# A change to a kernel

A Trainium2 kernel in raw Bass. Each change is traced through the code before it is run; then its result is given, and at the end why.

## The inputs

From the reference program:

~~~python
kernel_name = 'mk_gnn_ffn_d1_gnn_r8_1ee2d4'
~~~

The reference program's inputs, by name, type and shape:

~~~text
x: float32 [1250, 512]
src: int32 [41250]
dst: int32 [41250]
L0_gnn_wc: float32 [512, 512]
L0_gnn_wn: float32 [512, 512]
L0_gnn_bias: float32 [512]
L0_ffn_Wr: float32 [512, 8]
L0_ffn_br: float32 [8]
L0_ffn_W1: float32 [8, 512, 512]
L0_ffn_b1: float32 [8, 512]
L0_ffn_W2: float32 [8, 512, 512]
L0_ffn_b2: float32 [8, 512]
~~~

## The kernel

This version passes the check below. Parts that the changes do not touch are left out, as marked.

~~~python
import numpy as np
import concourse.bass as bass
from concourse import mybir
from contextlib import ExitStack
P = 128
H = 512
KC = H // P
N = 1250
E_EDGES = 41250
NEXP = 8
NT = -(-N // P)
LAST = N - (NT - 1) * P
NS = NT * P
# ... lines 14 to 22 left out
QN = 32
QB = P // QN
QC = QN * SB
ROW = H + 2
TOKT = (N - NEXP) // P + NEXP
SLOTS = TOKT * P
PAD_SRC, PAD_DST = 16384, 8192
N_PAD_EDGES = ETP * P - E_EDGES
EPS = 1e-5
# ... lines 32 to 39 stand in the diff
ACT_TILES_0 = [r for r in range(TPC) if r % 8]
BASE = [P * r // TPC - MARGIN for r in range(TPC)]
# ... lines 42 to 58 left out
T_EARLY = T_BASE + P
T_TRI = T_BASE + ETP
# ... lines 61 to 70 stand in the diff
    p = np.arange(P)
    t[:, T_ID:T_ID + P] = np.eye(P)
    t[:, T_TRI:T_TRI + P] = p[:, None] < p[None, :]
    t[:, T_IOTA:T_BASE] = np.arange(WC, dtype=np.float16).view(np.float32)
    t[:, T_SMALL:T_PAD] = np.arange(TOKT)
# ... lines 76 to 89 stand in the diff
    if not isinstance(n, int) or n > 0:
        eng.wait_ge(sem, n)
class Chain:
    def __init__(self, eng, sem, base=0):
        self.eng, self.sem, self.base, self.n = eng, sem, base, 0
    def mark(self, ins):
        self.n += 1
        ins.then_inc(self.sem, 1)
        return self.n
    def need(self, n):
        self.eng.wait_ge(self.sem, self.base + n)
    def link(self, ins):
        self.need(self.mark(ins))
def build(nc, x, src, dst, wc, wn, bias, Wr, br, W1, b1, W2, b2, tab, out):
    f32, bf16, f16, i32 = mybir.dt.float32, mybir.dt.bfloat16, mybir.dt.float16, mybir.dt.int32
    f32r = mybir.dt.float32r
    ALU, ACT, AX = mybir.AluOpType, mybir.ActivationFunctionType, mybir.AxisListType.X
# ... lines 107 to 109 left out
    with ctx:
        def sb(name, shape, dt):
            return ctx.enter_context(nc.sbuf_tensor(name, shape, dt))
# ... lines 113 to 141 left out
        X = xrow[:, :].rearrange("p (i c) -> p i c", i=NT)
        xT = sb("xT", [P, KC * P], f32)
        y_out = xrow[:, 0:H]
        b2_b = xrow[:, NT * ROW - NEXP * H:]
        hid = sb("hid", [P, H], f32)[:, :]
        xn = sb("xn", [P, H], f32)
        bias_b = sb("bias_b", [P, H], f32)
# ... lines 149 to 162 stand in the diff
        onesb = sb("onesb", [P, P], bf16)
        onesf = sb("onesf", [P, P], f32)
        r0 = W1_LATE * KC * H
        raw = w1_sb[:, r0:r0 + 2 * 3 * P].bitcast(i32).rearrange("p (a c) -> p a c", a=2)
# ... lines 167 to 184 left out
        rcount = sb("rcount", [P, 1], f32)
        stat2 = sb("stat2", [P, 6], f32)
# ... lines 187 to 203 stand in the diff
        tiles_to = sb("tiles_to", [P, NEXP], f32)
        first_slot = sb("first_slot", [P, NEXP], f32)
        past = carve(TOKT * NEXP).rearrange("p (j e) -> p j e", j=TOKT)
        exp_f = sb("exp_f", [P, TOKT], f32)
        exp_i = sb("exp_i", [P, TOKT], i32)
        exp_hot = carve(TOKT * NEXP).rearrange("p (j e) -> p j e", j=TOKT)
        b1_sel = sb("b1_sel", [P, TOKT, KC], f32)
        b1_col = sb("b1_col", [P, KC], f32)
# ... lines 212 to 223 stand in the diff
        bankT = pb("bankT", [P, H])
# ... lines 225 to 238 stand in the diff
            b1col_ready""".split()
        S = {n: sem(n) for n in names}
        x_loaded = [sem(f"x_loaded{i}") for i in range(NT)]
        wn_loaded = [sem(f"wn_loaded{c}") for c in range(KC)]
        edges_loaded = [sem(f"edges_loaded{c}") for c in range(3)]
        rows_got = [sem(f"rows_got{j}") for j in range(AHEAD)]
        def s(name):
            return S[name]
# ... lines 247 to 250 left out
        def _(sp):
# ... lines 252 to 256 left out
            def load_last_edges():
                full = (E_EDGES - 2 * P * P) // P
                at = (2 * P + full) * P
# ... lines 260 to 297 left out
            with sp.Else():
                sp.wait_ge(s("lhs_ready"), 3)
                sp.dma_start(wide_iota, tab[:, T_COLS:]).then_inc(s("wide_loaded"), 16)
                def store_beta(i):
                    sp.wait_ge(s("beta_whole"), i + 1)
                    sp.dma_start(beta_rows[bass.ds(i * P, P), :], whole_beta).then_inc(s("beta_stored"), 16)
# ... lines 304 to 308 left out
            for e in range(W2_LATE):
                if e == W2_LATE - 1:
                    sp.wait_ge(rows_got[AHEAD - 1], 16)
                sp.dma_start(w2v[:, e], W2[e].rearrange("(k p) n -> p k n", p=P)).then_inc(s("w2_loaded"), 16)
# ... lines 313 to 316 left out
        def _(pool):
            pool.memset(eps[:, :], EPS).then_inc(s("consts_ready"), 1)
# ... lines 319 to 330 stand in the diff
            last_node, last_beta = pool.to_reg(N - 1), pool.to_reg(NS - 1)
            pool.wait_ge(s("small_loaded"), 64)
            pool.wait_ge(s("alpha_added"), NT)
            with pool.Fori(0, NT) as i:
                pool.tensor_tensor(X[:, bass.ds(i, 1), 0:H].squeeze(1), X[:, bass.ds(i, 1), 0:H].squeeze(1),
                                   bias_b[:, :], ALU.add).then_inc(s("bias_added"), 1)
# ... lines 337 to 340 left out
            with pool.Else():
                pool.wait_ge(s("beta_stored"), 16 * NT)
                pool.wait_ge(s("slow_lists"), 2)
                def gather(t, h):
                    wait_for(pool, s("edge_summed"), t + h * ETP)
                    pool.tensor_copy(gather_col[:, :], gather_at[:, bass.ds(t, 1)]).then_inc(s("col_ready"), 1)
# ... lines 347 to 352 left out
                for h in range(2):
                    gather(0, h)
# ... lines 355 to 364 stand in the diff
                pool.indirect_dma_start(rows[:, j, :], None, node_rows,
                                        bass.IndirectOffsetOnAxis(ap=node_i[:, j:j + 1], axis=0),
# ... lines 367 to 378 left out
        def _(act):
            def bank_evac(c, q):
                nc.scalar.activation(chunk[:, :, q * QN:(q + 1) * QN],
                                     bankA[q][:, 0:QC].rearrange("p (d s) -> p s d", s=SB), ACT.Copy,
                                     accum_out=bank_sums[:, bass.ds(c * QB + q, 1)]).then_inc(s("bank_out"), 1)
# ... lines 384 to 412 left out
            def body(i, first=False, final=False):
                def bank(q):
# ... lines 415 to 472 left out
            def second_norm(i):
                act.wait_ge(s("var2_ready"), i + 1)
# ... lines 475 to 501 stand in the diff
            def xs_evac(j):
                act.wait_ge(s("xs_turned"), j + 1)
                nc.scalar.copy(xT[:, :], bankT[:, :]).then_inc(s("xs_out"), 1)
# ... lines 505 to 517 left out
        def _(dve):
# ... lines 519 to 525 left out
            def edge_parts(c0, c1):
                for c in range(c0, c1):
                    dve.wait_ge(edges_loaded[c], 16 * (4 if c == 2 else 2))
                at = slice(c0 * P, c1 * P)
                V.tensor_scalar(lane_i[:, at], raw[:, 0, at], P - 1, None, ALU.bitwise_and)
                return ch.mark(V.tensor_scalar(block_i[:, at], raw[:, 0, at], 7, None, ALU.arith_shift_right))
            def edge_floats(c0, c1, parts):
                ch.need(parts)
                at = slice(c0 * P, c1 * P)
                V.tensor_scalar(rawf[:, 0, at], lane_i[:, at], 0.5, None, ALU.add)
                V.scalar_tensor_tensor(rawf[:, 1, at], raw[:, 1, at], float(SB), block_i[:, at], ALU.mult,
                                       ALU.add).then_inc(s("edges_float"), 1)
            def keys(c0, c1):
                dve.wait_ge(s("edges_turned"), c1)
                end = min(c1 * P, ETP)
                if c0 == 0:
                    V.tensor_tensor(key[:, 0:P], bankC[:, 0:P], tabs[:, T_BASE:T_EARLY],
                                    ALU.subtract).then_inc(s("keys_out"), 1)
                else:
                    V.tensor_copy(key[:, P:ETP], bankC[:, 0:ETP - P]).then_inc(s("keys_out"), 1)
# ... lines 546 to 552 stand in the diff
            parts = edge_parts(0, 1)
            dve.wait_ge(s("std_ready"), 1)
            V.reciprocal(rstd[:, :], std[:, :]).then_inc(s("rstd_ready"), 1)
            dve.wait_ge(s("rstd_ready"), 1)
            V.tensor_scalar(xn[:, :], X[:, 0, 0:H], mv[:, 0:1], rstd[:, :], ALU.subtract,
                            ALU.mult).then_inc(s("xn_ready"), 1)
            edge_floats(0, 1, parts)
            dve.wait_ge(s("tables_loaded"), 16)
# ... lines 561 to 563 left out
            def add_alpha(i):
                dve.wait_ge(s("alpha_done"), i + 1)
                V.tensor_tensor(X[:, bass.ds(i, 1), 0:H].squeeze(1), X[:, bass.ds(i, 1), 0:H].squeeze(1),
                                bankC[:, :], ALU.add).then_inc(s("alpha_added"), 1)
            def body(i, first=False, second=False, final=False):
                on_act = ACT_TILES_0 if first else ACT_TILES
                late = 4 if first else 0
# ... lines 571 to 627 left out
            dve.wait_ge(s("bank_out"), NT * QB)
            ch.link(V.tensor_reduce(count[:, :], bank_sums[:, :], AX, ALU.max))
            V.tensor_scalar(checks[:, 1:2], count[:, :], float(ADJ_EXACT), None, ALU.is_ge).then_inc(s("sums_checked"), 1)
            dve.wait_ge(s("checks_summed"), 1)
            ch.link(V.tensor_reduce(flag_f[:, :], bankB[:, 0:2], AX, ALU.add))
            V.tensor_scalar(flag_i[:, :], flag_f[:, :], float(N_PAD_EDGES), None, ALU.subtract).then_inc(s("flag_ready"), 1)
            dve.wait_ge(s("b1_turned"), 1)
            V.tensor_copy(b1T[:, :], bankC[:, 0:NEXP * KC]).then_inc(s("b1_ready"), 1)
            def second_norm(i, ch):
                ch.link(V.bn_stats(stat2[:, :], part[:, :]))
                V.tensor_copy(taker[:, 0:1], stat2[:, 0:1])
                V.bn_aggr(mv2[:, 0:2], stat2[:, :]).then_inc(s("var2_ready"), 1)
                dve.wait_ge(s("std2_ready"), i + 1)
                ch.link(V.reciprocal(mv2[:, 1:2], std2[:, :]))
# ... lines 642 to 647 stand in the diff
                def graph_out(i, par):
                    c = Chain(dve, s("dve_fast"), i * 4)
                    Xi = X[:, bass.ds(i, 1), 0:H].squeeze(1)
                    dve.wait_ge(s("counts_done"), i + 1)
                    c.link(V.tensor_tensor(count[:, :], bankA[2 + par][:, 0:1], padding[:, bass.ds(i, 1)], ALU.add))
                    c.link(V.reciprocal(rcount[:, :], count[:, :]))
                    dve.wait_ge(s("sums_done"), i + 1)
                    wait_for(dve, s("x1_kept"), i)
                    dve.wait_ge(s("bias_added"), i + 1)
                    V.scalar_tensor_tensor(part[:, :], bankA[par][:, :], rcount[:, 0:1], Xi, ALU.mult, ALU.add).then_inc(s("x1_ready"), 1)
                    dve.wait_ge(s("x1_ready"), i + 1)
                    second_norm(i, c)
# ... lines 660 to 668 stand in the diff
                    wait_for(dve, s("beta_stored"), i * 16)
                    V.tensor_tensor(whole_beta, beta[:, 0, bass.ds(i, 1), :].squeeze(1),
                                    beta[:, 1, bass.ds(i, 1), :].squeeze(1), ALU.add).then_inc(s("beta_whole"), 1)
# ... lines 672 to 683 left out
                V.tensor_scalar(gather_at, dst_f, float(NS - 1), None, ALU.min).then_inc(s("slow_lists"), 1)
                dve.wait_ge(s("wide_loaded"), 16)
                for h in range(2):
# ... lines 687 to 697 left out
                    sums = [bankA[0], bankA[1], bankA[2], bankA[3], bankT]
                    for b in range(HB):
# ... lines 700 to 703 left out
                        V.scalar_tensor_tensor(X[:, i, 0:H], sums[b][:, :], rcount[:, 0:1], X[:, i, 0:H],
                                               ALU.mult, ALU.add).then_inc(s("slow_x1"), 1)
                dve.wait_ge(s("slow_x1"), NT)
                def block_norm(i):
                    wait_for(dve, s("x1_kept"), i)
                    wait_for(dve, s("xn2_ready"), i)
                    V.tensor_copy(part[:, :], X[:, bass.ds(i, 1), 0:H].squeeze(1)).then_inc(s("x1_ready"), 1)
# ... lines 711 to 766 stand in the diff
                                    tiles_to[:, :].unsqueeze(1).broadcast_to(ft), ALU.is_ge))
            ch.link(V.tensor_reduce(exp_f[:, :], past[:, :, :], AX, ALU.add))
            ch.link(V.tensor_scalar(exp_f[:, :], exp_f[:, :], float(NEXP - 1), None, ALU.min))
            V.tensor_copy(exp_i[:, :], exp_f[:, :]).then_inc(s("experts_ready"), 1)
            ch.link(V.tensor_tensor(exp_hot[:, :, :], iota8.unsqueeze(1).broadcast_to(ft),
                                    exp_f[:, :].unsqueeze(2).broadcast_to(ft), ALU.is_equal))
            dve.wait_ge(s("b1_ready"), 1)
# ... lines 774 to 780 left out
            def xs_norm(j):
                wait_for(dve, s("xs_turned"), j)
                r = rows[:, bass.ds(j, 1), :].squeeze(1)
                V.tensor_scalar(xn[:, :], r[:, 0:H], r[:, H:H + 1], r[:, H + 1:H + 2], ALU.subtract,
                                ALU.mult).then_inc(s("xs_ready"), 1)
            def h_evac(j):
                dve.wait_ge(s("h_done"), j + 1)
                V.tensor_copy(hid, bankB[:, :]).then_inc(s("h_out"), 1)
                wait_for(dve, s("hT_ready"), j)
                V.tensor_copy(b1_col[:, :], b1_sel[:, bass.ds(j, 1), :].squeeze(1)).then_inc(s("b1col_ready"), 1)
            def add_b2(j):
                e = dve.value_load(exp_i[0:1, bass.ds(j, 1)], min_val=0, max_val=NEXP - 1)
                r = rows[:, bass.ds(j, 1), 0:H].squeeze(1)
                V.scalar_tensor_tensor(r, b2_b[:, bass.ds(e * H, H)], gate_s[:, bass.ds(j, 1)], r, ALU.mult,
                                       ALU.add).then_inc(s("b2_added"), 1)
            def result(j):
# ... lines 797 to 799 left out
                r = rows[:, bass.ds(j, 1), :].squeeze(1)
# ... lines 801 to 813 stand in the diff
            dve.wait_ge(s("at_slots"), 2)
# ... lines 815 to 820 stand in the diff
                if first:
# ... lines 822 to 834 left out
            result(TOKT - 1)
# ... lines 836 to 844 stand in the diff
                if c0:
# ... lines 846 to 851 left out
            def turn(c, k):
                pe.wait_ge(s("bank_out"), (c + 1) * QB)
                wait_for(pe, s("turned_out"), c * ROUNDS + k)
                for b in range(k * TURN, min((k + 1) * TURN, SB)):
                    at = (b - k * TURN) * P
                    last = mm(bankR[:, at:at + P], chunk[:, b, :], diff[:, :], start=True, stop=True)
                last.then_inc(s("turned"), 1)
            def tiles(i, g, first, final):
                pe.wait_ge(s("hot_ready"), i * NG + (g + 1))
                pe.wait_ge(s("stairs_ready"), i * NG + (g + 1))
                for r in range(g * GRP, (g + 1) * GRP):
                    for c, q, k0, n, col in segments(r):
# ... lines 864 to 866 left out
                        if start:
                            if c == 1:
                                pe.wait_ge(s("bank_out"), i * QB + (q + 1))
                            elif not first:
                                pe.wait_ge(s("bank_out"), i * QB + (q + 1 - QB))
                        last = mm(bankA[q][:, col:col + n], ring[:, r, 0:P], ring[:, r, P + k0:P + k0 + n],
                                  start=start, stop=True, skip_group_check=True)
                last.then_inc(s("tiles_done"), 1)
# ... lines 875 to 881 stand in the diff
                    last = nc.tensor.transpose(bankT[:, c * P:(c + 1) * P], xn[:, c * P:(c + 1) * P], ident)
# ... lines 883 to 889 stand in the diff
                pe.wait_ge(s("xT_ready"), i + 1)
# ... lines 891 to 944 left out
            mm(bankB[:, 0:2], onesf[:, :], checks[:, :], start=True, stop=True).then_inc(s("checks_summed"), 1)
# ... lines 946 to 951 left out
            def second_turn(i):
                pe.wait_ge(s("xn2_ready"), i + 1)
                for c in range(KC):
                    last = nc.tensor.transpose(bankT[:, c * P:(c + 1) * P], xn[:, c * P:(c + 1) * P], ident)
# ... lines 956 to 970 stand in the diff
                    last.then_inc(s("counts_done"), 1)
# ... lines 972 to 990 stand in the diff
                    pe.wait_ge(s("got_rows"), (t + 1) * 16)
                    pe.wait_ge(s("wide_ready"), t + 1)
                    for b in range(HB):
                        hot_b = wide_hot[:, b * P:(b + 1) * P]
                        mm(acc[b][:, :], hot_b, got_row, start=first, stop=True, skip_group_check=True)
                        last = mm(bankB[:, b:b + 1], hot_b, onesf[:, 0:1], start=first and b == 0, stop=True,
                                  skip_group_check=True)
                    last.then_inc(s("edge_summed"), 1)
                for h in range(2):
                    if h:
                        pe.wait_ge(s("slow_x1"), HB)
                    edge(h * ETP, first=True)
# ... lines 1003 to 1032 stand in the diff
                    last = nc.tensor.transpose(bankT[:, c * P:(c + 1) * P], xn[:, c * P:(c + 1) * P], ident)
                last.then_inc(s("xs_turned"), 1)
# ... lines 1035 to 1056 left out
            pe.wait_ge(s("experts_ready"), 1)
            xs_turn(0)
            pe.wait_ge(s("w1_loaded"), 16 * NEXP)
# ... lines 1060 to 1066 stand in the diff
            pe.wait_ge(s("w2_loaded"), 16 * NEXP)
            down(0)
# ... lines 1069 to 1096 left out
~~~

## The check

Each version is built for the chip and then run in the instruction-level simulator with its race detector on. The run must end, and the outputs must be finite and agree with the reference within bounds. A version can fail by a data race, a semaphore race, a deadlock, NaN or inf, wrong values, a read of memory that it has not written, or a refusal by the build. The simulator fills memory that was never written with NaN and refuses most reads of bytes that still belong to an earlier tile.

## Change 1, to the kernel above

~~~diff
--- before.py
+++ after.py
@@ -32,8 +32,9 @@
 HB = NT // 2
 TURN = 4
 ROUNDS = -(-SB // TURN)
-NPAY = 6
-POOL_HOTS = 3
+NPAY = 4
+EARLY = NT - 4
+GATE_SCALE = 8192.0
 AHEAD = 4
 ADJ_EXACT = 2048
 ACT_TILES = [r for r in range(TPC) if (r + 1) * 20 // TPC > r * 20 // TPC]
@@ -61,10 +62,11 @@
 T_SMALL = T_TRI + P
 T_PAD = T_SMALL + TOKT
 T_PAY = T_PAD + NT
-T_PLACE = T_PAY + NT * NPAY
+T_PLACE = T_PAY + 2 * NT
 T_DIFF = T_PLACE + NT * NEXP
 T_TRI8 = T_DIFF + P
-T_COLS = T_TRI8 + NEXP * NEXP
+T_PICK = T_TRI8 + NEXP * NEXP
+T_COLS = T_PICK + NEXP
 T_WIDE = HB * P
 def tables():
     t = np.zeros((P, T_COLS + T_WIDE), np.float32)
@@ -76,14 +78,14 @@
     t[:, T_BASE:T_BASE + ETP] = [SB * (P * i + b) for i in range(NT) for b in BASE]
     tok = P * np.arange(NT)[None, :] + p[:, None]
     t[:, T_PAD:T_PAD + NT] = tok >= N
-    pay = np.zeros((P, NT, NPAY))
-    pay[:, :, 0], pay[:, :, 1], pay[:, :, 2] = (tok - tok % P) * (tok < N), p[:, None] * (tok < N), tok < N
-    t[:, T_PAY:T_PAY + NT * NPAY] = pay.reshape(P, -1)
+    t[:, T_PAY:T_PAY + NT] = (tok + 1) * (tok < N)
+    t[:, T_PAY + NT:T_PLACE] = (tok < N) * GATE_SCALE
     t[:, T_PLACE:T_DIFF] = (np.arange(NEXP) + NEXP - 1 + 8 * NEXP * (tok >= N)[:, :, None]).reshape(P, -1)
     d = np.eye(P) / 2 - np.eye(P, k=-1) / 2
     d[0, P - 1] = 0.5
     t[:, T_DIFF:T_DIFF + P] = d
-    t[:, T_TRI8:T_COLS] = np.tril(np.ones((NEXP, NEXP)), -1).reshape(-1)
+    t[:, T_TRI8:T_PICK] = np.tril(np.ones((NEXP, NEXP)), -1).reshape(-1)
+    t[:, T_PICK:T_COLS] = p[:, None] % QN == np.arange(NEXP)
     t[:, T_COLS:] = np.arange(T_WIDE)
     return t
 def wait_for(eng, sem, n):
@@ -149,14 +151,15 @@
         part = sb("part", [P, H], f32)
         hidT = part[:, :]
         chunk = sb("chunk", [P, SB, P], f16)
-        lane_hot = chunk[:, :, :].bitcast(bf16)
+        lane_hot = chunk[:, :, :]
         tabs = sb("tabs", [P, T_COLS], f32)
         ident = tabs[:, T_ID:T_ID + P]
         iota8 = tabs[:, T_SMALL:T_SMALL + NEXP]
         iota_tiles = tabs[:, T_SMALL:T_PAD]
         iota16 = tabs[:, T_IOTA:T_BASE].bitcast(f16)
         not_top = tabs[:, T_PLACE:T_PLACE + NT * NEXP].rearrange("p (i e) -> p i e", i=NT)
-        tri8 = tabs[:, T_TRI8:T_COLS].rearrange("p (e f) -> p e f", e=NEXP)
+        tri8 = tabs[:, T_TRI8:T_PICK].rearrange("p (e f) -> p e f", e=NEXP)
+        pick = tabs[:, T_PICK:T_COLS]
         padding = tabs[:, T_PAD:T_PAD + NT]
         diff = sb("diff", [P, P], f16)
         trib = sb("trib", [P, P], bf16)
@@ -187,17 +190,20 @@
         mv2 = sb("mv2", [P, 2], f32)
         std2 = sb("std2", [P, 1], f32)
         gather_col = sb("gather_col", [P, 1], i32)
-        wr_sb = sb("wr_sb", [P, KC, NEXP], f32)
+        wr_sb = sb("wr_sb", [P, KC, QN], f32)
+        parts_sb = sb("parts_sb", [P, P], f32)
         br_b = sb("br_b", [P, NEXP], f32)
         b1_rows = sb("b1_rows", [NEXP * KC, P], f32)
         b1T = sb("b1T", [P, NEXP * KC], f32)
-        used = [TOKT * ROW]
+        used = [max(TOKT * ROW, NT * NS // 2 + 2 * NT * P)]
         def carve(n):
             used[0] += n
             assert used[0] <= NT * NS // 2 + 2 * KC * H
             return mid[:, used[0] - n:used[0]]
         logit, eqmax, shifted, expo, place = (carve(NT * NEXP).rearrange("p (i e) -> p i e", i=NT) for _ in range(5))
         hot = sb("hot", [P, NT, NEXP], bf16)
+        hot_sum = sb("hot_sum", [P, NT, NEXP], bf16)
+        token_scale = tabs[:, T_PAY + NT:T_PLACE]
         top, best, esum, slot_f = (sb(n, [P, NT], f32) for n in ("top", "best", "esum", "slot_f"))
         tiles_i = sb("tiles_i", [P, NEXP], i32)
         before = sb("before", [P, NEXP, NEXP], f32)
@@ -212,12 +218,14 @@
         row_at = sb("row_at", [P, 1], i32)
         gate = sb("gate", [P, NT], f32)
         gate_rest = sb("gate_rest", [P, NT], f32)
-        pay = sb("pay", [P, NT, NPAY], bf16)
-        slot_tile, slot_lane_f = sb("slot_tile", [P, NT], i32), sb("slot_lane_f", [P, NT], f32)
+        pay = sb("pay", [P, NT, NPAY], f16)
+        rank_tile, slot_lane = sb("rank_tile", [P, NT], i32), sb("slot_lane", [P, NT, 2], f16)
+        slot_tile = sb("slot_tile", [P, NT], f32)
         tile_hot = carve(NT * TOKT).rearrange("p (i j) -> p i j", i=NT)
-        sent = carve(NT * NPAY * TOKT // 2).bitcast(bf16).rearrange("p (i v j) -> p i v j", i=NT, v=NPAY)
+        sent = carve(NT * NPAY * TOKT // 2).bitcast(f16).rearrange("p (i v j) -> p i v j", i=NT, v=NPAY)
         got = carve(3 * TOKT).rearrange("p (v j) -> p v j", v=3)
         out_f = sb("out_f", [P, TOKT], f32)
+        empty = sb("empty", [P, TOKT], f32)
         node_i, out_i = sb("node_i", [P, TOKT], i32), sb("out_i", [P, TOKT], i32)
         gate_s = sb("gate_s", [P, TOKT], f32)
         bankA = [pb(f"bankA{q}", [P, H]) for q in range(QB)]
@@ -225,14 +233,14 @@
         bankB = pb("bankB", [P, H])
         bankC = pb("bankC", [P, H])
         bankR = pb("bankR", [P, H])
-        names = """pads_loaded tables_loaded more_tables small_loaded wc_loaded w1_loaded w2_loaded pad_rows_zero
+        names = """pads_loaded tables_loaded more_tables small_loaded wc_loaded w1_loaded w2_loaded pad_rows_zero wr_zero
             edge_pads_set lists_checked casts_ready consts_ready edges_float edges_turned lanes_out keys_out
             stats_ready
             var_ready std_ready rstd_ready xn_ready bias_added xT_turned xT_ready beta_done beta_hi
             beta_rest lhs_ready alpha_done alpha_added hot_ready tiles_done bank_out turned turned_out
             sums_checked checks_summed flag_ready dve_pre took took_slow counts_done sums_done x1_ready
-            x1_kept dve_fast dve_slow var2_ready std2_ready xn2_ready xn2_turned xT2_ready logits_done
-            shift_ready exp_ready chosen ranked dve_route slots_ready lanes_ready experts_ready b1_ready
+            x1_kept dve_fast dve_slow var2_ready std2_ready xn2_ready xn2_turned xT2_ready parts_done parts_out logits_done
+            shift_ready exp_ready chosen hot_summed ranked routed dve_route lanes_ready experts_ready b1_ready
             b1_turned b2_loaded b2_added stairs_ready rows_kept rows_stored later_rows sent_ready at_slots
             nodes_ready xs_ready xs_turned xs_out h_done h_out h_turned hT_ready y_done y_ready y_stored
             beta_whole beta_stored wide_loaded slow_lists dve_lists col_ready got_rows wide_ready edge_summed slow_x1
@@ -319,12 +327,14 @@
             pool.memset(onesb[:, :], 1.0).then_inc(s("consts_ready"), 1)
             pool.memset(raw[:, 0, 2 * P:3 * P], PAD_SRC)
             pool.memset(raw[:, 1, 2 * P:3 * P], PAD_DST).then_inc(s("edge_pads_set"), 1)
+            pool.memset(wr_sb[:, :, :], 0.0).then_inc(s("wr_zero"), 1)
             pool.memset(onesf[:, :], 1.0).then_inc(s("consts_ready"), 1)
             pool.wait_ge(s("wc_loaded"), 16)
             pool.dma_start(tabs[:, T_EARLY:T_COLS], tab[:, T_EARLY:T_COLS]).then_inc(s("more_tables"), 16)
             pool.dma_start(bias_b[:, :], bias.partition_broadcast(P)).then_inc(s("small_loaded"), 16)
             pool.dma_start(br_b[:, :], br.partition_broadcast(P)).then_inc(s("small_loaded"), 16)
-            pool.dma_start(wr_sb[:, :, :], Wr.rearrange("(k p) n -> p k n", p=P)).then_inc(s("small_loaded"), 16)
+            pool.wait_ge(s("wr_zero"), 1)
+            pool.dma_start(wr_sb[:, :, 0:NEXP], Wr.rearrange("(k p) n -> p k n", p=P)).then_inc(s("small_loaded"), 16)
             pool.dma_start(b1_rows[:, :], b1.rearrange("e (c p) -> (e c) p", p=P)).then_inc(s("small_loaded"), 16)
             def take_wait(took, col):
                 pool.tensor_tensor(taker[:, col:col + 1], eps[:, :], eps[:, :], ALU.add).then_inc(took, 1)
@@ -355,10 +365,6 @@
                     with pool.Fori(1, ETP) as t:
                         gather(t, h)
             pool.nop()
-            pool.wait_ge(s("slots_ready"), 1)
-            for i in range(POOL_HOTS):
-                last = pool.tensor_scalar(lane_hot[:, i, :], iota16[:, 0:P], slot_lane_f[:, i:i + 1], None, ALU.is_equal)
-            last.then_inc(s("lanes_ready"), 1)
             pool.wait_ge(s("rows_stored"), 16 * NT)
             pool.wait_ge(s("nodes_ready"), 1)
             for j in range(TOKT):
@@ -475,27 +481,36 @@
                 nc.scalar.activation(std2[:, :], mv2[:, 1:2], ACT.Sqrt, bias=eps[:, 0:1]).then_inc(s("std2_ready"), 1)
                 nc.scalar.copy(X[:, bass.ds(i, 1), 0:H].squeeze(1), part[:, :]).then_inc(s("x1_kept"), 1)
                 act.wait_ge(s("xn2_turned"), i + 1)
+                wait_for(act, s("parts_done"), i)
+                nc.scalar.copy(xT[:, :], bankT[:, :]).then_inc(s("xT2_ready"), 1)
+            def parts_copy(i):
+                act.wait_ge(s("parts_done"), i + 1)
                 wait_for(act, s("logits_done"), i)
-                nc.scalar.copy(xT[:, :], bankT[:, :]).then_inc(s("xT2_ready"), 1)
+                nc.scalar.copy(parts_sb[:, :], bankR[:, 0:P]).then_inc(s("parts_out"), 1)
             act.wait_ge(s("flag_ready"), 1)
             slow = act.value_load(flag_i[0:1, 0:1], min_val=0, max_val=1 << 30)
             with act.If(slow == 0):
-                def block_out(i, par, final=False):
+                def block_out(i, par, first=False, final=False):
                     if not final:
                         act.wait_ge(s("sums_done"), i + 1)
                         widen(i + 2, par)
+                    if not first:
+                        parts_copy(i - 1)
                     second_norm(i)
-                block_out(0, 0)
+                block_out(0, 0, first=True)
                 block_out(1, 1)
                 with act.Fori(1, NT // 2 - 1) as m:
                     for par in range(2):
                         block_out(m * 2 + par, par)
                 block_out(NT - 2, 0, final=True)
                 block_out(NT - 1, 1, final=True)
+                parts_copy(NT - 1)
             with act.Else():
                 second_norm(0)
+                parts_copy(0)
                 with act.Fori(1, NT) as i:
                     second_norm(i)
+                    parts_copy(i)
             act.nop()
             act.wait_ge(s("shift_ready"), 1)
             nc.scalar.activation(expo[:, :, :], shifted[:, :, :], ACT.Exp).then_inc(s("exp_ready"), 1)
@@ -546,7 +561,8 @@
             def rest_of_tables():
                 dve.wait_ge(s("more_tables"), 16)
                 V.tensor_copy(trib[:, :], tabs[:, T_TRI:T_TRI + P])
-                V.tensor_copy(pay[:, :, :], tabs[:, T_PAY:T_PAY + NT * NPAY].rearrange("p (i v) -> p i v", i=NT))
+                V.tensor_copy(pay[:, :, 0], tabs[:, T_PAY:T_PAY + NT])
+                V.memset(hot_sum[:, 0, :], 0.0).then_inc(s("hot_summed"), 1)
                 V.tensor_copy(diff[:, :], tabs[:, T_DIFF:T_DIFF + P]).then_inc(s("casts_ready"), 1)
                 V.tensor_tensor(key[:, P:ETP], key[:, P:ETP], tabs[:, T_EARLY:T_TRI],
                                 ALU.subtract).then_inc(s("keys_out"), 1)
@@ -642,6 +658,52 @@
                 wait_for(dve, s("xn2_turned"), i)
                 V.tensor_scalar(xn[:, :], part[:, :], mv2[:, 0:1], mv2[:, 1:2], ALU.subtract, ALU.mult).then_inc(s("xn2_ready"), 1)
                 V.tensor_copy(X[:, bass.ds(i, 1), H:H + 2].squeeze(1), mv2[:, :]).then_inc(s("rows_kept"), 1)
+            def choose(i):
+                c = Chain(dve, s("routed"), i * 5)
+                of = bass.ds(i, 1)
+                dve.wait_ge(s("logits_done"), i + 1)
+                mine = logit[:, of, :].squeeze(1)
+                c.link(V.tensor_tensor(mine, bankB[:, bass.ds(i * NEXP, NEXP)], br_b[:, :], ALU.add))
+                c.link(V.tensor_reduce(top[:, of], mine, AX, ALU.max))
+                at_top = eqmax[:, of, :].squeeze(1)
+                c.link(V.tensor_scalar(at_top, mine, top[:, of], None, ALU.is_equal))
+                c.link(V.scalar_tensor_tensor(place[:, of, :].squeeze(1), at_top, -float(NEXP - 1),
+                                              not_top[:, of, :].squeeze(1), ALU.mult, ALU.add))
+                c.link(V.tensor_reduce(best[:, of], place[:, of, :].squeeze(1), AX, ALU.min))
+                V.tensor_scalar(hot[:, of, :].squeeze(1), iota8, best[:, of], None, ALU.is_equal).then_inc(s("chosen"), 1)
+            def add_hot(i):
+                dve.wait_ge(s("chosen"), i + 1)
+                dve.wait_ge(s("hot_summed"), i + 1)
+                V.tensor_tensor(hot_sum[:, bass.ds(i + 1, 1), :].squeeze(1), hot_sum[:, bass.ds(i, 1), :].squeeze(1),
+                                hot[:, bass.ds(i, 1), :].squeeze(1), ALU.add).then_inc(s("hot_summed"), 1)
+            ch = Chain(dve, s("dve_route"))
+            full = [P, NT, NEXP]
+            def over_exp(ap):
+                return ap.unsqueeze(2).broadcast_to(full)
+            ranks = bankC[:, 0:NT * NEXP].rearrange("p (i e) -> p i e", e=NEXP)
+            def rank_of(i0, i1):
+                picked = ch.mark(V.tensor_tensor(past[:, i0:i1, :], ranks[:, i0:i1, :], hot[:, i0:i1, :], ALU.mult))
+                ch.need(picked)
+                return ch.mark(V.tensor_reduce(slot_f[:, i0:i1], past[:, i0:i1, :], AX, ALU.add))
+            def tile_of(i0, i1):
+                return ch.mark(V.tensor_scalar(rank_tile[:, i0:i1], slot_f[:, i0:i1], P / 2 - 0.5, 1.0 / P, ALU.subtract,
+                                               ALU.mult))
+            def lane_of(i0, i1):
+                two = [P, i1 - i0, 2]
+                return ch.mark(V.scalar_tensor_tensor(slot_lane[:, i0:i1, :],
+                                                      rank_tile[:, i0:i1].unsqueeze(2).broadcast_to(two), -float(P),
+                                                      slot_f[:, i0:i1].unsqueeze(2).broadcast_to(two), ALU.mult, ALU.add))
+            def lane_hots(i0, i1):
+                n = i1 - i0
+                pairs = [P, n, P // 2, 2]
+                return V.tensor_tensor(lane_hot[:, i0:i1, :].rearrange("p i (h t) -> p i h t", t=2),
+                                       iota16[:, 0:P].rearrange("p (h t) -> p h t", t=2).unsqueeze(1).broadcast_to(pairs),
+                                       slot_lane[:, i0:i1, :].unsqueeze(2).broadcast_to(pairs), ALU.is_equal)
+            def early_lanes(i0, i1):
+                ch.need(rank_of(i0, i1))
+                ch.need(tile_of(i0, i1))
+                ch.need(lane_of(i0, i1))
+                lane_hots(i0, i1).then_inc(s("lanes_ready"), 1)
             dve.wait_ge(s("flag_ready"), 1)
             slow = dve.value_load(flag_i[0:1, 0:1], min_val=0, max_val=1 << 30)
             with dve.If(slow == 0):
@@ -660,9 +722,18 @@
                     assert c.n == 4
                 graph_out(0, 0)
                 graph_out(1, 1)
-                with dve.Fori(1, NT // 2) as m:
+                with dve.Fori(1, NT // 2 - 1) as m:
                     for par in range(2):
+                        choose(m * 2 + (par - 2))
+                        add_hot(m * 2 + (par - 2))
                         graph_out(m * 2 + par, par)
+                for i in range(NT - 2, NT):
+                    if i == NT - 2:
+                        dve.wait_ge(s("ranked"), EARLY)
+                        early_lanes(0, EARLY)
+                    choose(i - 2)
+                    add_hot(i - 2)
+                    graph_out(i, i % 2)
             with dve.Else():
                 dve.wait_ge(s("lhs_ready"), 3)
                 def rejoin(i):
@@ -711,56 +782,53 @@
                     dve.wait_ge(s("x1_ready"), i + 1)
                     second_norm(i, Chain(dve, s("dve_slow"), 4 * HB + i * 2))
                 block_norm(0)
-                with dve.Fori(1, NT) as i:
+                with dve.Fori(1, NT - 1) as i:
                     block_norm(i)
+                    choose(i - 1)
+                    add_hot(i - 1)
+                block_norm(NT - 1)
+                dve.wait_ge(s("ranked"), NT - 2)
+                ch.n = 0
+                early_lanes(0, EARLY)
             dve.nop()
-            ch = Chain(dve, s("dve_route"))
-            dve.wait_ge(s("logits_done"), NT)
-            full = [P, NT, NEXP]
-            def over_exp(ap):
-                return ap.unsqueeze(2).broadcast_to(full)
-            def over_tiles(ap):
-                return ap.unsqueeze(1).broadcast_to(full)
-            logits = bankB[:, 0:NT * NEXP].rearrange("p (i e) -> p i e", e=NEXP)
-            ch.link(V.tensor_tensor(logit[:, :, :], logits, over_tiles(br_b[:, :]), ALU.add))
-            ch.link(V.tensor_reduce(top[:, :], logit[:, :, :], AX, ALU.max))
+            choose(NT - 2)
+            add_hot(NT - 2)
+            dve.wait_ge(s("ranked"), NT - 1)
+            early_lanes(EARLY, NT - 1)
+            choose(NT - 1)
             V.tensor_tensor(shifted[:, :, :], logit[:, :, :], over_exp(top[:, :]), ALU.subtract).then_inc(s("shift_ready"), 1)
-            ch.link(V.tensor_tensor(eqmax[:, :, :], logit[:, :, :], over_exp(top[:, :]), ALU.is_equal))
-            ch.link(V.scalar_tensor_tensor(place[:, :, :], eqmax[:, :, :], -float(NEXP - 1), not_top, ALU.mult, ALU.add))
-            ch.link(V.tensor_reduce(best[:, :], place[:, :, :], AX, ALU.min))
-            V.tensor_tensor(hot[:, :, :], over_tiles(iota8), over_exp(best[:, :]), ALU.is_equal).then_inc(s("chosen"), 1)
-            dve.wait_ge(s("exp_ready"), 1)
-            ch.link(V.tensor_reduce(esum[:, :], expo[:, :, :], AX, ALU.add))
-            ch.link(V.reciprocal(gate[:, :], esum[:, :]))
-            ch.link(V.tensor_tensor(gate[:, :], gate[:, :], pay[:, :, 2], ALU.mult))
-            dve.wait_ge(s("ranked"), 1)
-            ch.link(V.tensor_scalar(tiles_i[:, :], bankC[:, P:P + NEXP], P / 2 - 0.5, 1.0 / P, ALU.add, ALU.mult))
-            ch.link(V.tensor_tensor(before[:, :, :], tri8, tiles_i[:, :].unsqueeze(1).broadcast_to([P, NEXP, NEXP]), ALU.mult))
-            ch.link(V.tensor_reduce(first_slot[:, :], before[:, :, :], AX, ALU.add))
-            ch.link(V.scalar_tensor_tensor(place[:, :, :], over_tiles(first_slot[:, :]), float(P),
-                                           bankC[:, 0:NT * NEXP].rearrange("p (i e) -> p i e", e=NEXP), ALU.mult, ALU.add))
-            ch.link(V.tensor_tensor(place[:, :, :], place[:, :, :], hot[:, :, :], ALU.mult))
-            ch.link(V.tensor_reduce(slot_f[:, :], place[:, :, :], AX, ALU.add))
-            ch.link(V.tensor_scalar(slot_tile[:, :], slot_f[:, :], P / 2 - 0.5, 1.0 / P, ALU.subtract, ALU.mult))
-            V.scalar_tensor_tensor(slot_lane_f[:, :], slot_tile[:, :], -float(P), slot_f[:, :], ALU.mult,
-                                   ALU.add).then_inc(s("slots_ready"), 1)
-            dve.wait_ge(s("slots_ready"), 1)
+            dve.wait_ge(s("ranked"), NT)
+            tiled = ch.mark(V.tensor_scalar(tiles_i[:, :], bankC[:, P:P + NEXP], P / 2 - 0.5, 1.0 / P, ALU.add, ALU.mult))
+            ranked = rank_of(NT - 1, NT)
+            ch.need(tiled)
+            counted = ch.mark(V.tensor_tensor(before[:, :, :], tri8,
+                                              tiles_i[:, :].unsqueeze(1).broadcast_to([P, NEXP, NEXP]), ALU.mult))
+            ch.need(ranked)
+            placed = tile_of(NT - 1, NT)
+            ch.need(counted)
+            firsts = ch.mark(V.tensor_reduce(first_slot[:, :], before[:, :, :], AX, ALU.add))
+            ch.need(placed)
+            laned = lane_of(NT - 1, NT)
+            ch.need(firsts)
+            held = ch.mark(V.tensor_tensor(place[:, :, :], hot[:, :, :], first_slot[:, :].unsqueeze(1).broadcast_to(full),
+                                           ALU.mult))
+            ch.need(laned)
+            lane_hots(NT - 1, NT).then_inc(s("lanes_ready"), 1)
+            ch.need(held)
+            ch.link(V.tensor_reduce(slot_tile[:, :], place[:, :, :], AX, ALU.add))
+            ch.link(V.tensor_tensor(slot_tile[:, :], slot_tile[:, :], rank_tile[:, :], ALU.add))
             sh = [P, NT, TOKT]
-            V.tensor_tensor(tile_hot[:, :, :], iota_tiles.unsqueeze(1).broadcast_to(sh),
-                            slot_tile[:, :].unsqueeze(2).broadcast_to(sh), ALU.is_equal)
-            for i in range(POOL_HOTS, NT):
-                last = V.tensor_scalar(lane_hot[:, i, :], iota16[:, 0:P], slot_lane_f[:, i:i + 1], None, ALU.is_equal)
-            ch.link(last)
-            def send(v):
-                sh = [P, NT, NPAY // 2, TOKT]
-                V.tensor_tensor(sent[:, :, v:v + NPAY // 2, :], tile_hot[:, :, :].unsqueeze(2).broadcast_to(sh),
-                                pay[:, :, v:v + NPAY // 2].unsqueeze(3).broadcast_to(sh), ALU.mult).then_inc(s("sent_ready"), 1)
-            send(0)
+            ch.link(V.tensor_tensor(tile_hot[:, :, :], iota_tiles.unsqueeze(1).broadcast_to(sh),
+                                    slot_tile[:, :].unsqueeze(2).broadcast_to(sh), ALU.is_equal))
+            V.tensor_tensor(sent[:, :, 0, :], tile_hot[:, :, :], pay[:, :, 0].unsqueeze(2).broadcast_to(sh),
+                            ALU.mult).then_inc(s("sent_ready"), 1)
             dve.wait_ge(s("at_slots"), 1)
-            V.tensor_copy(node_i[:, :], bankC[:, 2 * P:2 * P + TOKT]).then_inc(s("nodes_ready"), 1)
+            V.tensor_scalar(node_i[:, :], bankC[:, 2 * P:2 * P + TOKT], 1.0, 0.0, ALU.subtract,
+                            ALU.max).then_inc(s("nodes_ready"), 1)
+            V.tensor_scalar(empty[:, :], bankC[:, 2 * P:2 * P + TOKT], 0.0, float(SLOTS), ALU.is_equal, ALU.mult)
             dve.wait_ge(s("nodes_ready"), 1)
-            ch.link(V.scalar_tensor_tensor(out_f[:, :], bankC[:, 2 * P + TOKT:2 * P + 2 * TOKT], -float(SLOTS), node_i[:, :], ALU.mult, ALU.add))
-            V.tensor_scalar(out_i[:, :], out_f[:, :], float(SLOTS), None, ALU.add)
+            ch.link(V.tensor_copy(out_f[:, :], node_i[:, :]))
+            V.tensor_tensor(out_i[:, :], out_f[:, :], empty[:, :], ALU.add)
             ft = [P, TOKT, NEXP]
             ch.link(V.tensor_tensor(tiles_to[:, :], first_slot[:, :], tiles_i[:, :], ALU.add))
             ch.link(V.tensor_tensor(past[:, :, :], iota_tiles.unsqueeze(2).broadcast_to(ft),
@@ -801,13 +869,19 @@
                 V.tensor_copy(row_at[:, :], out_i[:, bass.ds(j, 1)])
                 V.scalar_tensor_tensor(y_out, bankA[0][:, :], gate_s[:, bass.ds(j, 1)], r[:, 0:H], ALU.mult,
                                        ALU.add).then_inc(s("y_ready"), 1)
+            dve.wait_ge(s("exp_ready"), 1)
+            ch.link(V.tensor_reduce(esum[:, :], expo[:, :, :], AX, ALU.add))
+            ch.link(V.reciprocal(gate[:, :], esum[:, :]))
+            ch.link(V.tensor_tensor(gate[:, :], gate[:, :], token_scale, ALU.mult))
+            ch.link(V.tensor_copy(pay[:, :, 1], gate[:, :]))
+            ch.link(V.tensor_tensor(gate_rest[:, :], gate[:, :], pay[:, :, 1], ALU.subtract))
+            ch.link(V.tensor_copy(pay[:, :, 2], gate_rest[:, :]))
+            ch.link(V.tensor_tensor(pay[:, :, 3], gate_rest[:, :], pay[:, :, 2], ALU.subtract))
+            sh = [P, NT, NPAY - 1, TOKT]
+            V.tensor_tensor(sent[:, :, 1:NPAY, :], tile_hot[:, :, :].unsqueeze(2).broadcast_to(sh),
+                            pay[:, :, 1:NPAY].unsqueeze(3).broadcast_to(sh), ALU.mult).then_inc(s("sent_ready"), 1)
             dve.wait_ge(rows_got[0], 16)
             xs_norm(0)
-            ch.link(V.tensor_copy(pay[:, :, 3], gate[:, :]))
-            ch.link(V.tensor_tensor(gate_rest[:, :], gate[:, :], pay[:, :, 3], ALU.subtract))
-            ch.link(V.tensor_copy(pay[:, :, 4], gate_rest[:, :]))
-            ch.link(V.tensor_tensor(pay[:, :, 5], gate_rest[:, :], pay[:, :, 4], ALU.subtract))
-            send(NPAY // 2)
             dve.wait_ge(rows_got[1], 16)
             xs_norm(1)
             h_evac(0)
@@ -815,6 +889,7 @@
             ch.link(V.tensor_copy(got[:, :, :], bankR[:, 0:3 * TOKT].rearrange("p (v j) -> p v j", v=3)))
             ch.link(V.tensor_tensor(gate_s[:, :], got[:, 0, :], got[:, 1, :], ALU.add))
             ch.link(V.tensor_tensor(gate_s[:, :], gate_s[:, :], got[:, 2, :], ALU.add))
+            ch.link(V.tensor_scalar(gate_s[:, :], gate_s[:, :], 1.0 / GATE_SCALE, None, ALU.mult))
             def step(j, first=False):
                 xs_norm(j + 1)
                 h_evac(j)
@@ -836,9 +911,9 @@
         @block.tensor
         def _(pe):
             mm = nc.tensor.matmul
-            def warm(n):
+            def warm(bank, n):
                 for _ in range(n):
-                    mm(bankA[QB - 1][:, :], onesb[:, :], onesb[:, :].unsqueeze(1).broadcast_to([P, H // P, P]),
+                    mm(bank[:, :], onesb[:, :], onesb[:, :].unsqueeze(1).broadcast_to([P, H // P, P]),
                        start=True, stop=True)
             def turn_edges(c0, c1):
                 pe.wait_ge(s("edges_float"), 1 if c0 == 0 else 2)
@@ -875,7 +950,7 @@
             def body(i, first=False, second=False, final=False):
                 if first:
                     pe.wait_ge(s("consts_ready"), 2)
-                    warm(12)
+                    warm(bankA[QB - 1], 12)
                     pe.wait_ge(s("tables_loaded"), 16)
                 pe.wait_ge(s("xn_ready"), i + 1)
                 for c in range(KC):
@@ -883,7 +958,7 @@
                 last.then_inc(s("xT_turned"), 1)
                 if first:
                     turn_edges(0, 1)
-                    warm(2)
+                    warm(bankA[QB - 1], 2)
                 else:
                     tiles(i, 0, first, final)
                     tiles(i, 1, first, final)
@@ -956,15 +1031,28 @@
                 last.then_inc(s("xn2_turned"), 1)
             def router(i):
                 pe.wait_ge(s("xT2_ready"), i + 1)
+                wait_for(pe, s("parts_out"), i)
                 for c in range(KC):
-                    last = mm(bankB[:, bass.ds(i * NEXP, NEXP)], xT[:, c * P:(c + 1) * P], wr_sb[:, c, :],
-                              start=c == 0, stop=c == KC - 1)
-                last.then_inc(s("logits_done"), 1)
+                    last = mm(bankR[c * QN:(c + 1) * QN, 0:P], wr_sb[:, c, :], xT[:, c * P:(c + 1) * P],
+                              start=True, stop=True, skip_group_check=True)
+                last.then_inc(s("parts_done"), 1)
+            def join(i):
+                pe.wait_ge(s("parts_out"), i + 1)
+                wait_for(pe, s("routed"), i * 5 - 4)
+                mm(bankB[:, bass.ds(i * NEXP, NEXP)], parts_sb[:, :], pick, start=True,
+                   stop=True).then_inc(s("logits_done"), 1)
+            def rank(i):
+                pe.wait_ge(s("chosen"), i + 1)
+                pe.wait_ge(s("hot_summed"), i + 1)
+                at = bankC[:, bass.ds(i * NEXP, NEXP)]
+                mm(at, trib[:, :], hot[:, bass.ds(i, 1), :].squeeze(1), start=True, stop=True, skip_group_check=True)
+                return mm(at, onesb[:, :], hot_sum[:, bass.ds(i, 1), :].squeeze(1), start=False, stop=True,
+                          skip_group_check=True)
             pe.wait_ge(s("beta_rest"), NT)
             pe.wait_ge(s("flag_ready"), 1)
             slow = pe.value_load(flag_i[0:1, 0:1], min_val=0, max_val=1 << 30)
             with pe.If(slow == 0):
-                def sums(i, par, first=False):
+                def sums(i, par, first=False, second=False, late=False):
                     for d in range(NT):
                         last = mm(bankA[2 + par][:, 0:1], adj[:, d, bass.ds(i * P, P)], onesb[:, 0:1], start=d == 0,
                                   stop=d == NT - 1, skip_group_check=True)
@@ -972,19 +1060,38 @@
                     pe.wait_ge(s("lhs_ready"), i + 2)
                     for d in range(NT - 1 if first else 0, NT):
                         last = partial(d, par)
+                        if d == 2 and not first and not second:
+                            join(i - 2)
                         if d == HB and not first:
                             second_turn(i - 1)
                     last.then_inc(s("sums_done"), 1)
                     if not first:
                         router(i - 1)
+                    if not first and not second:
+                        if late:
+                            pe.wait_ge(s("dve_route"), 1)
+                        rank(i - 2).then_inc(s("ranked"), 1)
+                pe.wait_ge(s("b1_ready"), 1)
                 sums(0, 0, first=True)
-                sums(1, 1)
-                with pe.Fori(1, NT // 2) as m:
+                sums(1, 1, second=True)
+                for i in range(2, 4):
+                    pe.wait_ge(s("x1_ready"), i - 1)
+                    sums(i, i % 2)
+                with pe.Fori(2, NT // 2 - 1) as m:
                     for par in range(2):
                         pe.wait_ge(s("x1_ready"), m * 2 + (par - 1))
                         sums(m * 2 + par, par)
+                for i in range(NT - 2, NT):
+                    pe.wait_ge(s("x1_ready"), i - 1)
+                    sums(i, i % 2, late=True)
+                join(NT - 2)
+                pe.wait_ge(s("x1_ready"), NT - 1)
+                warm(bankA[0], 9)
                 second_turn(NT - 1)
+                warm(bankA[0], 2)
                 router(NT - 1)
+                rank(NT - 2).then_inc(s("ranked"), 1)
+                join(NT - 1)
             with pe.Else():
                 acc = [bankA[0], bankA[1], bankA[2], bankA[3], bankT]
                 def edge(t, first=False):
@@ -1003,30 +1110,31 @@
                     with pe.Fori(1, ETP) as t:
                         edge(t + h * ETP)
                 pe.wait_ge(s("slow_x1"), NT)
-                with pe.Fori(0, NT) as i:
+                pe.wait_ge(s("b1_ready"), 1)
+                second_turn(0)
+                router(0)
+                join(0)
+                with pe.Fori(1, NT) as i:
                     second_turn(i)
                     router(i)
+                    join(i)
+                    rank(i - 1).then_inc(s("ranked"), 1)
             pe.nop()
-            pe.wait_ge(s("chosen"), 1)
-            hv = hot[:, :, :].rearrange("p i e -> p (i e)")
-            W = NT * NEXP
-            mm(bankC[:, 0:W], trib[:, :], hv, start=True, stop=True, skip_group_check=True)
-            for k in range(1, NT):
-                mm(bankC[:, k * NEXP:W], onesb[:, :], hv[:, 0:W - k * NEXP], start=False, stop=True,
-                   skip_group_check=True)
-            for k in range(NT):
-                last = mm(bankC[:, P:P + NEXP], onesb[:, :], hv[:, k * NEXP:(k + 1) * NEXP], start=False, stop=True,
-                          skip_group_check=True)
-            last.then_inc(s("ranked"), 1)
-            pe.wait_ge(s("lanes_ready"), 1)
+            warm(bankA[0], 5)
+            rank(NT - 1)
+            mm(bankC[:, P:P + NEXP], onesb[:, :], hot_sum[:, NT - 1, :], start=False, stop=True, skip_group_check=True)
+            mm(bankC[:, P:P + NEXP], onesb[:, :], hot[:, NT - 1, :], start=False, stop=True,
+               skip_group_check=True).then_inc(s("ranked"), 1)
+            warm(bankA[0], 7)
             def to_slots(v, at, n):
                 for i in range(NT):
                     last = mm(at, lane_hot[:, i, :], sent[:, i, v:v + n, :].rearrange("p v j -> p (v j)"),
                               start=i == 0 and v > 0, stop=True, skip_group_check=True)
                 return last
+            pe.wait_ge(s("lanes_ready"), 3)
             pe.wait_ge(s("sent_ready"), 1)
-            to_slots(1, bankC[:, 2 * P:2 * P + 2 * TOKT], 2)
             to_slots(0, bankC[:, 2 * P:2 * P + TOKT], 1).then_inc(s("at_slots"), 1)
+            warm(bankA[1], 22)
             def xs_turn(j):
                 pe.wait_ge(s("xs_ready"), j + 1)
                 for c in range(KC):
@@ -1060,7 +1168,7 @@
             up(0)
             xs_turn(1)
             pe.wait_ge(s("sent_ready"), 2)
-            to_slots(3, bankR[:, 0:3 * TOKT], 3).then_inc(s("at_slots"), 1)
+            to_slots(1, bankR[:, 0:3 * TOKT], NPAY - 1).then_inc(s("at_slots"), 1)
             h_turn(0)
             up(1)
             xs_turn(2)
~~~

### Trace

1. The diff in order.
- Constants: `NPAY` 4, `EARLY` = 6, `GATE_SCALE`; `T_PAY` shrinks to 2*NT, `T_PICK` is new.
- Tables: pay becomes `(tok+1)` and a scale; `pick` is `p % 32 == e`.
- Buffers: `lane_hot` f16 over `chunk`; `wr_sb` 32 wide; new `parts_sb`, `hot_sum`, `empty`, `slot_lane`, `rank_tile`; the carve start is raised.
- Semaphores: `wr_zero`, `parts_done`, `parts_out`, `hot_summed`, `routed` added, `slots_ready` dropped.
- Pool: zeroes `wr_sb` and loses its lane hots.
- ACT: `parts_copy` from bankR.
- DVE: `choose`, `add_hot`, `early_lanes` enter the block loops; gate work moves later.
- PE: `router` goes to bankR, `join` to bankB, `rank` to bankC, plus `warm` on bankA[0] and bankA[1].

2. Carving. NT=10, NS=1280, TOKT=17, ROW=514. The start is max(8738, 6400+2560=8960) = 8960, the cap 6400+4096 = 10496. Carves: 400 + 136 + 136 + 170 + 10*4*17/2=340 + 51 = 1233, ending at 10193. The assert holds. Does early writing of `logit` hit live data? `rows` ends at 8738 and adj's NT*NS 16-bit elements occupy 6400 words. The extra 2*NT*P words match two widened buffers, though that declaration is left out. In the slow branch the carves are first written after `slow_x1` reaches NT.

3. Router zeros. Columns 8..31 of `wr_sb` come from `pool.memset(wr_sb...)`, and the DMA is issued after `pool.wait_ge(s("wr_zero"), 1)`, so `small_loaded` implies both. Four matmuls write bankR at partitions 0, 32, 64, 96 with `start=True`. The Trainium skill on PSUM says a first matmul clears its bank on the quadrants written only, so they do not disturb one another; it also lets different column tiles share a bank. K=128, M=32, N=128 fp32 fits one bank. All 128 partitions are written before `parts_copy` reads them.

4. Join arithmetic: out[m,e] = sum over k of parts[k,m]*(k%32==e), which adds the four K chunks. Correct. `pick` lies in T_EARLY:T_COLS, loaded by `more_tables`, which DVE awaits in `rest_of_tables` long before.

5. Reuse of bankR, `parts_sb`, xT and bankB. `router(i)` waits `parts_out` >= i, so copy i-1 has read bankR. `parts_copy(i)` waits `logits_done` >= i, so join i-1 has read `parts_sb`. The xT copy waits `parts_done` >= i. `join(i)` waits `routed` >= 5i-4, the first link of `choose(i-1)`, its only bankB read. For i=0 that is -4 and `wait_for` skips it; for i=9 it is 41. Each choose has exactly five links, so base i*5 agrees.

6. Does the fast branch deadlock? Take block 5. `sums(5)` reaches join(3) at d==2: needs `parts_out` 4, copy 3, made in ACT `block_out(4)` after router(3) in `sums(4)`. second_turn(4) needs `graph_out(4)`, which DVE runs after choose(2), whose join ran in `sums(4)`. router(4) needs ACT's `second_norm(4)`. rank(3) needs choose(3), which precedes `graph_out(5)` and needs only join(3). ACT's `block_out(5)` blocks on `parts_done` 5, router(4), after `sums_done`. No cycle.

7. The ends. PE runs i=0,1, then 2,3, then m=2,3 (4..7), then 8,9. DVE's Fori(1,4) covers 2..7 and chooses 0..5; at 8 and 9 it chooses 6 and 7, then 8 and 9 after the nop. `ranked`: rank 0..7 give 8, rank(8) gives 9, the final count matmul 10. DVE waits 6, 9, 10. join(8) needs copy 8, issued first in ACT `block_out(9)` after router(8). All reachable.

8. Could `early_lanes(0, 6)` read bankC while PE writes it? `ranked` >= 6 means rank(5) is complete. rank(6) waits `dve_route` >= 1, the multiply that reads PSUM, and `chosen` >= 7, from a choose after it. `early_lanes(6, 9)` runs before choose(9), which rank(9) awaits. Closed. The `b1T` read of bankC is closed by `pe.wait_ge(s("b1_ready"), 1)`.

9. Accumulation bits in bankC. Every rank starts with `start=True`, clearing the bits but leaving earlier columns' data, as the Trainium skill on PSUM states. After rank(9), columns 128..135 and 256..272 have clear bits, so their first `start=False` matmul overwrites and the next adds. `hot_sum[9]` holds hot 0..8, and adding hot[9] makes the totals. `hot_summed`: memset 1, add_hot 0..8 reach 10; rank(9) wants 10, and index 9 is the largest written.

10. Slow branch. DVE loop i=1..8 chooses 0..7; block_norm(9) follows, then `ranked` >= 8, met by rank(7) at PE trip 8. rank(8) needs choose(8), after the early lanes. `ch.n = 0` puts the counts back to 3 by either branch. Whether left-out slow lines use `ch` is not shown; the printed ones make their own Chain.

11. Lane numbers. `slot_f` is the rank within an expert; (127-63.5)/128 = 0.496 rounds to 0, 128 gives 0.504 and 1, rank 0 gives -0.496 and 0. Tiles are whole per expert, so lane = rank - 128*tile and slot tile = first tile + rank tile. Padding tokens get zero hot and zero pay. f16 holds 0..127 and tok+1 up to 1250 exactly; the gate times 8192 is at most 8192. The empty slot yields node 0 and row SLOTS, as before.

12. Same-engine reads in the tail: each `need` names its producer, in the order tiled, ranked, counted, placed, firsts, laned, held. `empty` is unmarked, but a later link on DVE's FIFO queue is awaited before its reader. `pay[:, :, 3]` is linked before `sent`. hot[9] is covered through `chosen` and `ranked` 10.

13. Warm matmuls. bankA[0] was last read by graph_out(8), covered by `x1_ready` >= 9. bankA[1] was read by graph_out(9), whose `xn2_ready` 10 second_turn(9) awaits. In the slow branch `slow_x1` = NT covers both.

14. `lane_hots` uses three free dims, as the replaced `send` did. `lane_hot` lies over `chunk`, whose turn matmuls all come before the first `rank` on PE, and `early_lanes` runs behind a wait for `ranked`; `lanes_ready` gets 3 increments and PE waits 3. `at_slots` and `sent_ready` still total 2.

15. No fault found. The riskiest access is DVE's read of bankC between rank matmuls, closed by `pe.wait_ge(s("dve_route"), 1)` together with the `chosen` wait. Residual doubt lies in left-out aliases of `mid` and in builder rules for the 32-column fp32 matmuls. The forecast is a pass.

Verdict before the run: it passes the check (chance of passing: 82 in 100).

### Result

The version passed the check.

## Why change 1 passed

A near version deadlocked:

~~~text
DeadlockException: Deadlock detected!
simulate(): machine quiescent with 19 timeline(s) still parked — deadlock:
  core 0 I-181: parked on SemWait { wait: SyncWait { sync_type: semaphore, id: 217, ant_name: Some("rows_got3"), wait_mode: sem_ge_imm, wait_value: Some(16), wait_reg: None }, receive_overhead_ns: 0 }
  core 0 I-2256: parked on SemWait { wait: SyncWait { sync_type: semaphore, id: 162, ant_name: Some("dve_route"), wait_mode: sem_ge_imm, wait_value: Some(9), wait_reg: None }, receive_overhead_ns: 7 }
[cut]
~~~

From that version to this one:

~~~diff
--- before.py
+++ after.py
@@ -789,4 +789,5 @@
                 block_norm(NT - 1)
                 dve.wait_ge(s("ranked"), NT - 2)
+                ch.n = 0
                 early_lanes(0, EARLY)
             dve.nop()
~~~

The weakest place is `ch`, a build-time count shared by two exclusive branches. The code's rule is that `need(n)` waits for `base + n`, and n advances whenever Python emits a mark, whichever branch runs.

`early_lanes(0, EARLY)` makes four marks: two in `rank_of`, one each in `tile_of` and `lane_of`. It is emitted under both `dve.If(slow == 0)` and `dve.Else()`, but a run executes only one. `ch.n = 0` in the slow branch makes both copies wait for 1 to 4, and the code after `dve.nop()` starts at mark 5.

Without that line the slow copy takes 5 to 8, and the first mark after the nop, in `early_lanes(EARLY, NT - 1)`, is 9. On the fast branch the semaphore then holds 4 + 1 = 5, and `ch.need(picked)` never ends. The message shows this: `dve_route` parked at `wait_value: Some(9)`. The slow branch would have parked earlier, at 5, so the fast branch ran. The wait on `rows_got3` is likely downstream, since the gathers wait for `nodes_ready`, which DVE posts later.

The slow branch with the reset: not run by that message.

On a chip. No chip run of this version is shown, and a pass in the simulator leaves that open.

The trace in hindsight. Step 10 decided it: it alone quotes `ch.n = 0`, the line that the near version lacks. Its count is false: "puts the counts back to 3" should be 4, since `rank_of` marks twice and `tile_of` and `lane_of` once each. With 4 the near version's wait of 9 follows as 4 + 4 + 1; with 3 it would be 7. Step 15 put the main risk on bankC reads and did not mention this count.

The pass settles, for the simulator, the doubts about left-out aliases of `mid` on the branch that ran and about the builder accepting the 32-column fp32 matmuls. Step 2 rested on left-out declarations, and step 10 on left-out slow lines.

To carry over. When a helper that advances a build-time semaphore count is emitted in both arms of a runtime branch, count its marks per arm and check that the count after the join equals what either single arm increments.
